# A change to a kernel

A Trainium2 kernel in Tile. Each change is traced through the code before it is run; then its result is given, and at the end why.

## The inputs

From the reference program:

~~~python
kernel_name = 'mk_adj_resnorm_d2_adj_256_610800'
def setup_inputs(seed: int = 0):
    np.random.seed(seed)
    _w = jnp.asarray
    def _rec_inputs():
        import jax
        import jax.numpy as jnp
        _gk = jax.random.key(seed)
        x = -0.0005207 + 1.001 * jax.random.normal(jax.random.fold_in(_gk, 1), (8, 2048, 256), jnp.float32)
        _a = jax.random.bernoulli(jax.random.fold_in(_gk, 2), 0.0078125, (2048, 2048))
        _a = jnp.logical_or(_a, jnp.swapaxes(_a, -1, -2))
        _a = jnp.logical_or(_a, jnp.eye(2048, dtype=bool))
        adj = _a.astype(jnp.int32)
        return x, adj
    x, adj = _rec_inputs()
    def _L0_gnn_setup():
        import jax, jax.numpy as jnp
        import numpy as np
        import math
        CHUNK = 256
        NUM_HEADS = 4
        EPS = 1e-05
        key = jax.random.key(seed)
        ks = jax.random.split(key, 12)
        B, N, F = (4, 2048, 256)
        x = jax.random.normal(ks[0], (B, N, F), dtype=jnp.float32)
        adj_matrix = jax.random.randint(ks[1], (N, N), 0, 2, dtype=jnp.int32)
        s = 1.0 / math.sqrt(F)
        Wq = jax.random.normal(ks[2], (F, F), dtype=jnp.float32) * s
        bq = jnp.zeros((F,), dtype=jnp.float32)
        Wk = jax.random.normal(ks[3], (F, F), dtype=jnp.float32) * s
        bk = jnp.zeros((F,), dtype=jnp.float32)
        Wv = jax.random.normal(ks[4], (F, F), dtype=jnp.float32) * s
        bv = jnp.zeros((F,), dtype=jnp.float32)
        Wo = jax.random.normal(ks[5], (F, F), dtype=jnp.float32) * s
        bo = jnp.zeros((F,), dtype=jnp.float32)
        gamma = jnp.ones((F,), dtype=jnp.float32)
        beta = jnp.zeros((F,), dtype=jnp.float32)
        return {'x': x, 'adj_matrix': adj_matrix, 'Wq': Wq, 'bq': bq, 'Wk': Wk, 'bk': bk, 'Wv': Wv, 'bv': bv, 'Wo': Wo, 'bo': bo, 'gamma': gamma, 'beta': beta}
    _L0_gnn_all = _L0_gnn_setup()
    _L0_gnn_in = {k: v for k, v in _L0_gnn_all.items() if k in ('Wq', 'bq', 'Wk', 'bk', 'Wv', 'bv', 'Wo', 'bo', 'gamma', 'beta', )}
    del _L0_gnn_all
    def _L1_gnn_setup():
        import jax, jax.numpy as jnp
        import numpy as np
        B, N, IN_F = (8, 1024, 256)
        N_H, D_F = (4, 64)
        NEG_SLOPE = 0.2
        key = jax.random.key(seed)
        k1, k2, k3, k4 = jax.random.split(key, 4)
        h = jax.random.normal(k1, (B, N, IN_F), dtype=jnp.float32)
        adj = jax.random.randint(k2, (N, N), 0, 2, dtype=jnp.int32)
        W = jax.random.normal(k3, (IN_F, N_H * D_F), dtype=jnp.float32) * IN_F ** (-0.5)
        a = jax.random.normal(k4, (N_H, 2 * D_F), dtype=jnp.float32) * D_F ** (-0.5)
        return {'h': h, 'adj': adj, 'W': W, 'a': a}
    _L1_gnn_all = _L1_gnn_setup()
    _L1_gnn_in = {k: v for k, v in _L1_gnn_all.items() if k in ('W', 'a', )}
    del _L1_gnn_all
    return {
        "x": x,
        "adj": adj,
        "L0_gnn_Wq": _L0_gnn_in["Wq"],
        "L0_gnn_bq": _L0_gnn_in["bq"],
        "L0_gnn_Wk": _L0_gnn_in["Wk"],
        "L0_gnn_bk": _L0_gnn_in["bk"],
        "L0_gnn_Wv": _L0_gnn_in["Wv"],
        "L0_gnn_bv": _L0_gnn_in["bv"],
        "L0_gnn_Wo": _L0_gnn_in["Wo"],
        "L0_gnn_bo": _L0_gnn_in["bo"],
        "L0_gnn_gamma": _L0_gnn_in["gamma"],
        "L0_gnn_beta": _L0_gnn_in["beta"],
        "L1_gnn_W": _L1_gnn_in["W"],
        "L1_gnn_a": _L1_gnn_in["a"],
    }
~~~

## The kernel

This version passes the check below. Parts that the changes do not touch are left out, as marked.

~~~python
from contextlib import ExitStack
import concourse.bass as bass
import concourse.tile as tile
from concourse import mybir
from concourse.masks import make_identity
from concourse._compat import with_exitstack
F32 = mybir.dt.float32
BF16 = mybir.dt.bfloat16
I32 = mybir.dt.int32
I8 = mybir.dt.int8
U8 = mybir.dt.uint8
AF = mybir.ActivationFunctionType
ALU = mybir.AluOpType
AX = mybir.AxisListType
P = 128
CH = 512
# ... lines 17 to 36 left out
):
    nc = tc.nc
    B, N, F = x.shape
    H, D = a_src.shape
    NT = N // P
    NCH = N // CH
    KC = F // P
    HP = H // 2
    D1 = D + 1
    EPS = 1e-5
    SLOPE = 0.2
    CHUNK = 256
    NK = N // CHUNK
    KT = CHUNK // P
    QT = CH // P
    CLIP = 10.0 * 8.0
    FAR = 100.0
    BANKS = (8, 8)
    PIECES = (6, 5, 5)
    assert D == 64 and KC == HP and 2 * D == P and sum(BANKS) == NT
    SQ = 32
    QS = HP * NK
# ... lines 59 to 64 stand in the diff
    STEP = TILES // SLOTS
    LATE = 18
    WIDE = max(BANKS)
    JG = 2
    AHEAD_E = 3
    n_banks = WIDE // QT
# ... lines 71 to 86 stand in the diff
                mybir.EngineType.PE,
                mybir.EngineType.Activation,
                mybir.EngineType.DVE,
                mybir.EngineType.Pool,
                mybir.EngineType.SP,
            }
        )
# ... lines 94 to 106 stand in the diff
    vaug = big.tile([P, NT, H, D1], F32, tag="vaug", name="vaug")
    clipD = [tc.dram_tile([P, NT, CH], I8, name=f"clipD{q}") for q in range(NCH)]
    edgeD = [tc.dram_tile([P, NT, n * P], U8, name=f"edgeD{m}") for m, n in enumerate(BANKS)]
    rowD = tc.dram_tile([B, H, N], F32, name="rowD")
    x1D = tc.dram_tile([B, N, F], F32, name="x1D")
    ctxD = tc.dram_tile([B, N, F], F32, name="ctxD")
# ... lines 113 to 124 left out
    def row(ap, name):
# ... lines 126 to 140 left out
    nhalf = consts.tile([P, QT], F32, tag="nhalf", name="nhalf")
# ... lines 142 to 148 left out
    def finish_constants():
        for k, a_sb in enumerate(aa):
            for c in range(KC):
                wa = small.tile([P, F], F32, tag="ee", name="wa")
                nc.vector.tensor_mul(wa, w1_sb[:, c, :F], a_sb)
                nc.vector.tensor_reduce(
                    w1_sb[:, c, F + k * H : F + (k + 1) * H],
                    wa.rearrange("p (h d) -> p h d", h=H),
# ... lines 157 to 163 stand in the diff
                lhsT=bv_sb[:, c : c + 1].to_broadcast([P, P]),
                rhs=wo_sb[:, c, :],
                start=(c == 0),
                stop=(c == KC - 1),
# ... lines 168 to 176 left out
    class Masks:
        def __init__(self):
            self.pieces = [
                (QT * q + u, m) for q in range(NCH) for m in range(len(PIECES)) for u in range(QT)
            ]
            self.raw, self.bits, self.done = [], [], []
            self.next = 0
        def step(self):
            send()
            if self.next < len(self.pieces):
# ... lines 187 to 192 left out
                self.raw.append((t, m, araw))
                self.next += 1
            if self.bits:
                t, m, ab = self.bits.pop(0)
                self.turn(t, m, ab)
# ... lines 198 to 204 stand in the diff
            return self.next < len(self.pieces) or self.raw or self.bits
        def turn(self, t, m, ab):
            n, j0 = PIECES[m], sum(PIECES[:m])
            pm = one_bank([P, max(PIECES), P], "pm", BF16)
            for k in range(n):
# ... lines 210 to 216 stand in the diff
            at = (t - FIRST[mi]) * P
            def stores():
                nc.sync.dma_start(
                    out=clipD[q][:, j0 : j0 + n, u * P : (u + 1) * P], in_=clip[:, :n]
                )
                nc.sync.dma_start(out=edgeD[mi][:, j0 : j0 + n, at : at + P], in_=edge[:, :n])
            outgoing.append(stores)
# ... lines 224 to 226 left out
        t = blocks.tile([P, QT, F], F32, tag="xb", name=name)
        nc.sync.dma_start(out=t, in_=by_node(x, b, g))
        return t
    def load_squares(dst, src):
        for c in range(src.shape[1] // P):
            for a in range(P // SQ):
                f0 = c * P + a * SQ
                nc.sync.dma_start(
# ... lines 235 to 250 stand in the diff
                nc.tensor.transpose(
                    pt[:, c, k * P : (k + 1) * P], src[:, k, c * P : (c + 1) * P], identf
                )
        copy(dst, pt)
        return dst
    def project(b, g):
        cols = slice(g * CH, (g + 1) * CH)
        st = {}
        def load():
            st["x"] = load_turned(x, b, g, "xp") if b else load_x(b, g, "xp")
        def turn():
            if b:
                st["xT"] = turned(st["x"], "xT")
            else:
                st["xT"] = transposed(st["x"], "xT", nc.vector.tensor_copy)
        def linear(dst, w, bias, apart=False):
# ... lines 267 to 284 left out
        def values():
            pv = two_banks([P, QT, F], "pv")
            for u in range(QT):
                for kc in range(KC):
                    nc.tensor.matmul(
                        pv[:, u, :],
                        lhsT=st["xT"][:, kc, u * P : (u + 1) * P],
                        rhs=wv_sb[:, kc, :],
                        start=(kc == 0),
                        stop=(kc == KC - 1),
                    )
            nc.scalar.copy(
                vaug[:, QT * g : QT * (g + 1), :, :D],
                pv.rearrange("p t (h d) -> p t h d", h=H),
            )
        return [
            load,
            turn,
            lambda: linear(kT, wk_sb, bk_sb),
            values,
            lambda: linear(qT, wq_sb, bq_sb, b > 0 and g == NCH - 1),
# ... lines 306 to 368 stand in the diff
        del probs[s]
        rd = small.tile([P, 2, QT, 1], F32, tag="rd", name="rd")
        nc.vector.reciprocal(rd, raw[:, :, :, D:D1])
        if c == 0:
            accs[q, hp] = small.tile([P, QT, 2, D], F32, tag="acc", name="acc")
        accv = accs[q, hp].rearrange("p t k d -> p k t d")
        part = accv
        if c:
            part = small.tile([P, 2, QT, D], F32, tag="part", name="part", bufs=1)
        nc.gpsimd.tensor_mul(part, raw[:, :, :, :D], rd.to_broadcast([P, 2, QT, D]))
        if c:
            nc.gpsimd.tensor_add(accv, accv, part)
    sums = {}
# ... lines 382 to 387 left out
    def load_context(b, q, hp):
        t = small.tile([P, 1, CH], F32, tag="ctx", name="ctx", bufs=1)
        load_squares(t, ctxD[b, q * CH : (q + 1) * CH, hp * P : (hp + 1) * P])
        sums[q, hp] = t
    def turn_context(q, hp):
# ... lines 393 to 399 stand in the diff
            )
        nc.scalar.copy(qT[:, hp, q * CH : (q + 1) * CH], pt)
    class Norm:
        def __init__(self, src, name):
            self.src, self.name = src, name
            self.mv = small.tile([P, QT, 2], F32, tag="mv", name="mv_" + name)
        def stats(self, ks):
            sts = []
            for k in ks:
                st = small.tile([P, 6], F32, tag="st", name="st_" + self.name, bufs=4)
                nc.vector.bn_stats(st, self.src[:, k, :])
                sts.append(st)
            for k, st in zip(ks, sts):
                nc.vector.bn_aggr(self.mv[:, k, :], st)
            if ks[-1] == QT - 1:
                self.rs = small.tile([P, QT], F32, tag="rs", name="rs_" + self.name)
                self.off = small.tile([P, QT], F32, tag="off", name="off_" + self.name)
                nc.vector.tensor_scalar(self.rs, self.mv[:, :, 1], EPS, None, ALU.add)
# ... lines 418 to 423 stand in the diff
                    dst[:, k, :],
                    self.src[:, k, :],
                    AF.Identity,
                    bias=self.off[:, k : k + 1],
                    scale=self.rs[:, k : k + 1],
                )
    class Between:
# ... lines 431 to 449 stand in the diff
                    for z in parts:
                        nc.tensor.matmul(
                            po[z, k, :],
                            lhsT=qT[:, c, t * P + z.start : t * P + z.stop],
                            rhs=wo_sb[:, c, :],
                            start=(c == 0),
                            stop=(c == KC - 1),
                        )
            self.po = po
        def add(self, us):
            here = slice(us[0], us[0] + len(us))
# ... lines 461 to 477 stand in the diff
            self.x1T = transposed(self.y, "x1T")
        def values(self, us, parts=HALVES):
            n, t = len(us), QT * self.g + us[0]
            pw = two_banks([P, n, CH], "pw")
            for k, u in enumerate(us):
                for c in range(KC):
                    for z in parts:
                        nc.tensor.matmul(
# ... lines 486 to 489 left out
                            stop=(c == KC - 1),
                        )
            nc.scalar.copy(
                self.waug[:, t : t + n, :, :D],
                pw[:, :, :F].rearrange("p k (h d) -> p k h d", h=H),
            )
# ... lines 496 to 541 stand in the diff
        topb = top.unsqueeze(2).to_broadcast([P, H, NT])
        ed = small.tile([P, H, NT], F32, tag="ed", name="ed", bufs=1)
        gd = small.tile([P, H, NT], F32, tag="gd", name="gd")
# ... lines 545 to 556 stand in the diff
                rhs=identf[:H, :H],
                start=True,
                stop=True,
            )
            nc.vector.tensor_copy(top, pb[:, :H])
            nc.vector.tensor_add(s, s, topb)
            nc.vector.tensor_scalar(s, s, FAR, None, ALU.min)
            nc.scalar.activation(s, s, AF.Exp, scale=1.0 - SLOPE)
            nc.vector.tensor_sub(d, d, topb)
            nc.vector.tensor_scalar(d, d, -FAR, None, ALU.max)
# ... lines 567 to 573 stand in the diff
            nc.scalar.dma_start(out=rowD[b].rearrange("h (t p) -> (h t) p", p=P), in_=flat)
            nc.gpsimd.tensor_copy(waug[:, :, :, D], ed.rearrange("p h t -> p t h"))
            for h in range(H):
                nc.gpsimd.tensor_mul(
                    waug[:, :, h, :D],
# ... lines 579 to 582 left out
    class Layer1:
        def __init__(self, b, gd, waug):
            self.b, self.gd, self.waug = b, gd, waug
            self.made = self.used = 0
            self.rows, self.edge, self.e = {}, {}, {}
            self.tail = []
            for k in range(AHEAD_E):
                self.load_edge(k)
            self.load_row(0)
        def load_row(self, n):
            if n < len(UNITS):
                m, h = UNITS[n]
                srow = small.tile([P, WIDE * P], F32, tag="srow", name="srow")
# ... lines 596 to 600 left out
        def load_edge(self, k):
            n, jg = k // (NT // JG), k % (NT // JG)
            if n < len(UNITS):
                m, _ = UNITS[n]
                et = edges.tile([P, JG, WIDE * P], U8, tag="et", name="et")
# ... lines 606 to 632 left out
        def use(self):
# ... lines 634 to 652 left out
            if j == NT - 1 and not (self.b == B - 1 and n == len(UNITS) - 1):
                raw = small.tile([P, WIDE, D1], F32, tag="sums", name="sums", bufs=1)
# ... lines 655 to 657 left out
        def rest(self, steps):
            for _ in range(steps):
                if self.tail and next(self.tail[0], None) is None:
                    self.tail.pop(0)
        def close(self, u, raw):
# ... lines 663 to 675 left out
            hp = raw[:, :, :D]
# ... lines 677 to 679 left out
            nc.vector.scalar_tensor_tensor(
# ... lines 681 to 685 left out
                op1=ALU.add,
            )
        def step(self):
            self.rest(1)
            for _ in range(STEP):
# ... lines 691 to 706 stand in the diff
            f = slice(0, (H - 1) * D)
            nc.vector.tensor_add(self.h[:, :, f], self.h[:, :, f], self.x[:, :, f])
        def last(self, pa):
            f = slice((H - 1) * D, F)
            dn = small.tile([P, QT, 1], F32, tag="dn", name="dn")
            nc.vector.tensor_scalar(dn, pa[:, :, D:D1], 1e-30, None, ALU.max)
            nc.vector.reciprocal(dn, dn)
            hh = small.tile([P, QT, D], F32, tag="raw", name="hh")
# ... lines 715 to 717 left out
            hp = small.tile([P, QT, D], F32, tag="acc", name="hp")
# ... lines 719 to 722 left out
            nc.vector.scalar_tensor_tensor(
                self.h[:, :, f], ee, 1.0, hp, op0=ALU.min, op1=ALU.add
            )
# ... lines 726 to 732 stand in the diff
                src, dst = self.h[:, k, :], o[:, k, :]
                if k % 2:
                    nc.vector.tensor_scalar(dst, src, rs, off, ALU.mult, ALU.add)
# ... lines 736 to 756 stand in the diff
    groups[1][0]()
    for _ in range(2):
        masks.step()
    groups[0][1]()
    for g in range(NCH):
        _, _, keys, values, queries = groups[g]
        keys()
        masks.step()
        values()
        masks.step()
        if g + 1 < NCH:
            groups[g + 1][1]()
        if g + 2 < NCH:
# ... lines 770 to 799 stand in the diff
        10: [(2, "finish")],
# ... lines 801 to 814 stand in the diff
    lower = None
    for b in range(B):
# ... lines 817 to 903 stand in the diff
        gd, fs = factors(b, sd, waug)
        group = None
        every = tuple(range(QT))
        def begin():
            nonlocal group
            group = Between(b, NCH - 1, sd, waug)
# ... lines 910 to 922 stand in the diff
            lambda: group.values((2, 3), parts),
        ]
# ... lines 925 to 941 stand in the diff
            send()
            piece()
        send()
        undone = lower.tail if lower else []
# ... lines 946 to 959 stand in the diff
        for end in ends:
            next(end, None)
def kernel(**inputs):
# ... lines 963 to 967 left out
    D = pick("L1_gnn_a").shape[1] // 2
# ... lines 969 to 998 left out
~~~

## The check

Each version is built for the chip and then run in the instruction-level simulator with its race detector on. The run must end, and the outputs must be finite and agree with the reference within bounds. A version can fail by a data race, a semaphore race, a deadlock, NaN or inf, wrong values, a read of memory that it has not written, or a refusal by the build. The simulator fills memory that was never written with NaN and refuses most reads of bytes that still belong to an earlier tile. Tile gives a tile its slot at its first write; tiles of one tag take their slots in the order in which the code first writes them, while other ready work may be reordered; a deadlock over slots is found when the kernel is built.

## Change 1, to the kernel above

~~~diff
--- before.py
+++ after.py
@@ -59,6 +59,8 @@
     HALVES = (slice(0, D), slice(D, P))
     WHOLE = (slice(0, P),)
     SLOTS = NCH * QS
+    PAIRS = SLOTS // 2
+    QP = QS // 2
     UNITS = [(m, h) for m in range(len(BANKS)) for h in range(H)]
     FIRST = [sum(BANKS[:m]) for m in range(len(BANKS))]
     TILES = len(UNITS) * NT
@@ -71,16 +73,14 @@
     assert TILES == STEP * SLOTS and NT % JG == 0 and all(n == WIDE for n in BANKS)
     consts = ctx.enter_context(tc.tile_pool(name="consts", bufs=1))
     big = ctx.enter_context(tc.tile_pool(name="big", bufs=1))
-    prp = ctx.enter_context(tc.tile_pool(name="prp", bufs=4))
+    prp = ctx.enter_context(tc.tile_pool(name="prp", bufs=7))
     ep = ctx.enter_context(tc.tile_pool(name="ep", bufs=3))
-    slabs = ctx.enter_context(tc.tile_pool(name="slabs", bufs=4))
+    slabs = ctx.enter_context(tc.tile_pool(name="slabs", bufs=2))
     edges = ctx.enter_context(tc.tile_pool(name="edges", bufs=4))
     blocks = ctx.enter_context(tc.tile_pool(name="blocks", bufs=2))
     small = ctx.enter_context(tc.tile_pool(name="small", bufs=2))
     psA = ctx.enter_context(tc.tile_pool(name="psA", bufs=1, space=bass.MemoryType.PSUM))
-    psC = ctx.enter_context(tc.tile_pool(name="psC", bufs=1, space=bass.MemoryType.PSUM))
     psL = ctx.enter_context(tc.tile_pool(name="psL", bufs=1, space=bass.MemoryType.PSUM))
-    psM = ctx.enter_context(tc.tile_pool(name="psM", bufs=1, space=bass.MemoryType.PSUM))
     ctx.enter_context(
         tc.manual_schedule(
             engines={
@@ -94,13 +94,11 @@
     )
     turn_of, bank_of = [0], [0]
     def two_banks(shape, name):
-        turn_of[0] ^= 1
+        turn_of[0] = (turn_of[0] + 1) % 3
         return psA.tile(shape, F32, tag=f"psA{turn_of[0]}", name=name)
     def one_bank(shape, name, kind=F32):
         bank_of[0] ^= 1
         return psL.tile(shape, kind, tag=f"psL{bank_of[0]}", name=name)
-    def spare_bank(shape, name):
-        return psM.tile(shape, F32, tag="psM", name=name)
     qT = big.tile([P, KC, N], F32, tag="qT", name="qT")
     kT = big.tile([P, KC, N], F32, tag="kT", name="kT")
     h1 = big.tile([P, NT, F], F32, tag="h1", name="h1")
@@ -157,7 +155,7 @@
                     AX.X,
                     ALU.add,
                 )
-        pb0 = psM.tile([P, CH], F32, tag="psM", name="pb0")
+        pb0 = two_banks([P, CH], "pb0")
         for c in range(KC):
             nc.tensor.matmul(
                 pb0[:, :F],
@@ -198,7 +196,7 @@
             if len(self.raw) > 2 or (self.raw and self.next == len(self.pieces)):
                 t, m, araw = self.raw.pop(0)
                 w = PIECES[m] * P
-                ab = small.tile([P, max(PIECES) * P], BF16, tag="hh", name="ab")
+                ab = small.tile([P, max(PIECES) * P], BF16, tag="srow", name="ab")
                 nc.vector.tensor_scalar(ab[:, :w], araw[:, :w], 0, None, ALU.not_equal)
                 self.bits.append((t, m, ab))
         def left(self):
@@ -210,7 +208,7 @@
                 nc.tensor.transpose(pm[:, k, :], ab[:, k * P : (k + 1) * P], identb)
             clip = small.tile([P, max(PIECES), P], I8, tag="ee", name="clip")
             nc.vector.tensor_scalar(clip[:, :n], pm[:, :n], 2 * CLIP, -CLIP, ALU.mult, ALU.add)
-            edge = small.tile([P, max(PIECES), P], U8, tag="hp", name="edge")
+            edge = edges.tile([P, max(PIECES), P], U8, tag="et", name="edge")
             nc.scalar.copy(edge[:, :n], pm[:, :n])
             q, u = t // QT, t % QT
             mi = max(k for k in range(len(BANKS)) if FIRST[k] <= t)
@@ -235,16 +233,21 @@
                     out=dst[a * SQ : (a + 1) * SQ, c, :].rearrange("r (k s) -> r k s", s=SQ),
                     in_=src[:, f0 : f0 + SQ].rearrange("(k r) s -> r k s", r=SQ),
                 )
-    def load_turned(dram, b, g, name):
-        t = blocks.tile([P, KC, CH], F32, tag="xb", name=name)
+    def load_turned(dram, b, g, name, t=None):
+        if t is None:
+            t = blocks.tile([P, KC, CH], F32, tag="xb", name=name)
         load_squares(t, dram[b, g * CH : (g + 1) * CH, :])
         return t
+    def turned_tile(name):
+        if name == "xT":
+            return prp.tile([P, KC, CH], F32, tag="pr", name=name)
+        return blocks.tile([P, KC, CH], F32, tag="x1T", name=name, bufs=1)
     def turned(t, name):
-        dst = blocks.tile([P, KC, CH], F32, tag="xT", name=name)
+        dst = turned_tile(name)
         nc.vector.transpose(dst.rearrange("p c n -> p (c n)"), t.rearrange("p c n -> p (c n)"))
         return dst
     def transposed(src, name, copy=nc.scalar.copy):
-        dst = blocks.tile([P, KC, CH], F32, tag="xT", name=name)
+        dst = turned_tile(name)
         pt = two_banks([P, KC, CH], "pt")
         for c in range(KC):
             for k in range(QT):
@@ -306,63 +309,69 @@
         ]
     where = [(s // QS, s % QS // NK, s % NK) for s in range(SLOTS)]
     slab_of, probs, raws, accs = {}, {}, {}, {}
-    def load_slab(s):
+    def load_slab(p):
+        q, hp, c = where[2 * p]
+        slab = slabs.tile([P, 2 * KT, CH], I8, tag="slab", name="slab")
+        nc.sync.dma_start(out=slab, in_=clipD[q][:, KT * c : KT * (c + 2), :])
+        slab_of[p] = slab
+    def unit(s, u):
         q, hp, c = where[s]
-        slab = slabs.tile([P, KT, CH], I8, tag="slab", name="slab")
-        nc.sync.dma_start(out=slab, in_=clipD[q][:, KT * c : KT * (c + 1), :])
-        slab_of[s] = slab
-    def scores(s):
-        q, hp, c = where[s]
-        slab = slab_of.pop(s)
+        t = KT * c + u
         cols = slice(q * CH, (q + 1) * CH)
-        pss = []
-        for u in range(KT):
-            t = KT * c + u
-            ps = two_banks([P, 2, CH], "ps")
+        ps = two_banks([P, 2, CH], "ps")
+        for z in range(2):
             for k in range(2):
                 rows = slice(k * D, (k + 1) * D)
                 nc.tensor.matmul(
-                    ps[:, k, :],
-                    lhsT=kT[rows, hp, t * P : (t + 1) * P],
+                    ps[z * D : (z + 1) * D, k, :],
+                    lhsT=kT[rows, hp, t * P + z * D : t * P + (z + 1) * D],
                     rhs=qT[rows, hp, cols],
                     start=True,
                     stop=True,
                 )
-            pss.append(ps)
-        probs[s] = []
-        for u in range(KT):
-            pr = prp.tile([P, 2, CH], F32, tag="pr", name="pr")
-            nc.vector.scalar_tensor_tensor(
-                pr,
-                pss[u],
-                -CLIP,
-                slab[:, u, :].unsqueeze(1).to_broadcast([P, 2, CH]),
-                op0=ALU.max,
-                op1=ALU.min,
-            )
-            probs[s].append(pr)
+        return ps
+    def evict(s, u, ps):
+        pr = prp.tile([P, 2, CH], F32, tag="pr", name="pr")
+        row = slab_of[s // 2][:, s % 2 * KT + u, :]
+        nc.vector.scalar_tensor_tensor(
+            pr,
+            ps,
+            -CLIP,
+            row.unsqueeze(1).to_broadcast([P, 2, CH]),
+            op0=ALU.max,
+            op1=ALU.min,
+        )
+        probs.setdefault(s, []).append(pr)
+    def units_of(p):
+        return [(s, u) for s in (2 * p, 2 * p + 1) for u in range(KT)]
+    def burst(p):
+        us = units_of(p)
+        pss = [unit(*us[k]) for k in range(3)]
+        evict(*us[0], pss[0])
+        pss.append(unit(*us[3]))
+        return list(zip(us, pss))[1:]
     def exps(s, u):
         pr = probs[s][u]
         nc.scalar.activation(pr, pr, AF.Exp, scale=0.125)
-    def product(s, k, spare=None):
+    def product(s):
         q, hp, c = where[s]
-        if k == 0:
-            raws[s] = small.tile([P, 2, QT, D1], F32, tag="raw", name="raw")
-        if spare:
-            pc = spare([P, QT, D1], "pc")
-        else:
-            pc = psC.tile([P, QT, D1], F32, tag="psC", name="pc")
-        for i in range(QT):
-            for u in range(KT):
-                for z in range(2):
-                    nc.tensor.matmul(
-                        pc[z * D : (z + 1) * D, i, :],
-                        lhsT=probs[s][u][:, k, i * P + z * D : i * P + (z + 1) * D],
-                        rhs=vaug[:, KT * c + u, 2 * hp + k, :],
-                        start=(u == 0),
-                        stop=(u == KT - 1),
-                    )
-        nc.scalar.copy(raws[s][:, k], pc)
+        raws[s] = small.tile([P, 2, QT, D1], F32, tag="raw", name="raw")
+        pc = two_banks([P, 2, CH], "pc")
+        for k in range(2):
+            for i in range(QT):
+                to = slice(i * D1, (i + 1) * D1)
+                for u in range(KT):
+                    for z in range(2):
+                        nc.tensor.matmul(
+                            pc[z * D : (z + 1) * D, k, to],
+                            lhsT=probs[s][u][:, k, i * P + z * D : i * P + (z + 1) * D],
+                            rhs=vaug[:, KT * c + u, 2 * hp + k, :],
+                            start=(u == 0),
+                            stop=(u == KT - 1),
+                        )
+        nc.scalar.copy(
+            raws[s].rearrange("p k i d -> p k (i d)"), pc[:, :, : QT * D1]
+        )
     def normalize(s):
         q, hp, c = where[s]
         raw = raws.pop(s)
@@ -393,7 +402,7 @@
         nc.vector.transpose(qT[:, hp, q * CH : (q + 1) * CH], sums.pop((q, hp))[:, 0, :])
     def context(q, hp):
         acc = accs.pop((q, hp))
-        pt = psM.tile([P, CH], F32, tag="psM", name="pt")
+        pt = two_banks([P, CH], "pt")
         for i in range(QT):
             nc.tensor.transpose(
                 pt[:, i * P : (i + 1) * P], acc[:, i].rearrange("p k d -> p (k d)"), identf
@@ -418,6 +427,31 @@
                 nc.vector.tensor_scalar(self.off, self.mv[:, :, 0], -1.0, None, ALU.mult)
                 nc.gpsimd.tensor_tensor(self.rs, self.rs, nhalf, ALU.pow)
                 nc.gpsimd.tensor_mul(self.off, self.off, self.rs)
+        def sums(self, ks):
+            for k in ks:
+                junk = small.tile([P, F], BF16, tag="junk", name="junk", bufs=1)
+                nc.scalar.activation(
+                    junk, self.src[:, k, :], AF.Copy, accum_out=self.mv[:, k, 0:1]
+                )
+        def centre(self):
+            self.mean = small.tile([P, QT], F32, tag="mean", name="mean_" + self.name)
+            nc.gpsimd.tensor_scalar(self.mean, self.mv[:, :, 0], -1.0 / F, None, ALU.mult)
+        def squares(self, ks):
+            for k in ks:
+                junk = small.tile([P, F], BF16, tag="junk", name="junk", bufs=1)
+                nc.scalar.activation(
+                    junk,
+                    self.src[:, k, :],
+                    AF.Square,
+                    bias=self.mean[:, k : k + 1],
+                    accum_out=self.mv[:, k, 1:2],
+                )
+        def factors(self):
+            self.rs = small.tile([P, QT], F32, tag="rs", name="rs_" + self.name)
+            self.off = small.tile([P, QT], F32, tag="off", name="off_" + self.name)
+            nc.gpsimd.tensor_scalar(self.rs, self.mv[:, :, 1], 1.0 / F, EPS, ALU.mult, ALU.add)
+            nc.gpsimd.tensor_tensor(self.rs, self.rs, nhalf, ALU.pow)
+            nc.gpsimd.tensor_mul(self.off, self.mean, self.rs)
         def apply(self, dst):
             for k in range(QT):
                 nc.scalar.activation(
@@ -431,19 +465,19 @@
         def __init__(self, b, g, sd, waug):
             self.b, self.g, self.sd, self.waug = b, g, sd, waug
             self.r = load_x(b, g, "xg")
-            self.y = blocks.tile([P, QT, F], F32, tag="y", name="y")
-        def bias(self):
+            self.y = blocks.tile([P, QT, F], F32, tag="y", name="y", bufs=1)
+        def bias(self, by):
             row = bo_sb.unsqueeze(1).to_broadcast([P, QT, F])
-            nc.vector.tensor_add(self.r, self.r, row)
-        def shift(self):
+            by.tensor_add(self.r, self.r, row)
+        def shift(self, by):
             row = beta_sb.unsqueeze(1).to_broadcast([P, QT, F])
-            nc.vector.tensor_add(self.r, self.r, row)
+            by.tensor_add(self.r, self.r, row)
         def output(self, us, parts=HALVES):
             n = len(us)
             if n == QT:
                 po = two_banks([P, QT, F], "po")
             else:
-                po = psM.tile([P, 2, F], F32, tag="psM", name="po")
+                po = two_banks([P, 2, F], "po")
             for k, u in enumerate(us):
                 t = QT * self.g + u
                 for c in range(KC):
@@ -461,17 +495,17 @@
             nc.vector.tensor_add(self.y[:, here, :], self.po, self.r[:, here, :])
             if us[0] == 0:
                 self.a = Norm(self.y, "a")
-        def scale(self):
+        def scale(self, by):
             row = gamma_sb.unsqueeze(1).to_broadcast([P, QT, F])
-            nc.vector.tensor_mul(self.y, self.y, row)
+            by.tensor_mul(self.y, self.y, row)
         def again(self):
             nc.vector.tensor_add(self.y, self.y, self.r)
             self.b2 = Norm(self.y, "b")
         def finish(self):
             self.b2.apply(self.y)
             nc.scalar.dma_start(out=by_node(x1D, self.b, self.g), in_=self.y)
-        def load(self):
-            self.t = load_turned(x1D, self.b, self.g, "x1t")
+        def load(self, t=None):
+            self.t = load_turned(x1D, self.b, self.g, "x1t", t)
         def turn(self):
             self.x1T = turned(self.t, "x1T")
         def turn_all(self):
@@ -496,46 +530,42 @@
             nc.scalar.copy(
                 self.sd[:, :, t : t + n], pw[:, :, F : F + 2 * H].rearrange("p k x -> p x k")
             )
-    AHEAD = {12: lambda o: o.load()}
-    BESIDE = {
-        1: [lambda o: o.bias()],
-        4: [lambda o: o.add((0, 1))],
-        5: [lambda o: o.add((2, 3)), lambda o: o.a.stats((0, 1))],
-        6: [lambda o: o.a.stats((2, 3)), lambda o: o.shift()],
-        8: [lambda o: o.scale()],
-        9: [lambda o: o.again(), lambda o: o.b2.stats((0, 1))],
-        10: [lambda o: o.b2.stats((2, 3))],
-        14: [lambda o: o.turn()],
+    FIRST_PAIRS = {
+        2: lambda o: o.add((0, 1)),
+        3: lambda o: o.add((2, 3)),
     }
-    BEHIND = {
-        3: lambda o: o.output((0, 1)),
-        4: lambda o: o.output((2, 3)),
-        7: lambda o: o.a.apply(o.y),
-        11: lambda o: o.finish(),
-        15: lambda o: o.values((0, 1)),
+    ON_ACT = {
+        2: lambda o: o.a.sums((0, 1)),
+        3: lambda o: o.a.sums((2, 3)),
+        4: lambda o: o.a.squares((0, 1, 2, 3)),
+        5: lambda o: o.a.apply(o.y),
+        7: lambda o: o.b2.sums((0, 1, 2, 3)),
     }
-    WIDE_BESIDE = {
-        1: [lambda o: o.bias()],
-        4: [lambda o: o.add((0, 1))],
-        5: [lambda o: o.add((2, 3))],
-        6: [lambda o: o.a.stats((0, 1))],
-        7: [lambda o: o.a.stats((2, 3))],
-        8: [lambda o: o.shift()],
-        10: [lambda o: o.scale()],
-        11: [lambda o: o.again()],
-        12: [lambda o: o.b2.stats((0, 1))],
-        13: [lambda o: o.b2.stats((2, 3))],
+    LATE_ON = {
+        1: lambda o: o.bias(nc.gpsimd),
+        3: lambda o: (o.a.centre(), o.shift(nc.gpsimd)),
+        4: lambda o: o.a.factors(),
+        5: lambda o: o.scale(nc.gpsimd),
+        6: lambda o: o.again(),
+        7: lambda o: o.b2.centre(),
     }
-    WIDE_BEHIND = {
-        3: lambda o: o.output((0, 1)),
-        4: lambda o: o.output((2, 3)),
-        8: lambda o: o.a.apply(o.y),
-        14: lambda o: o.finish(),
+    LAST_ON_PE = {
+        1: lambda o: o.output((0, 1)),
+        2: lambda o: o.output((2, 3)),
     }
-    LATER_AHEAD = {0: lambda o: o.load()}
-    LATER_BESIDE = {2: lambda o: o.turn()}
-    LATER_BEHIND = {5: lambda o: o.values((0, 1)), 7: lambda o: o.values((2, 3))}
-    BESIDE_0 = {i: steps for i, steps in BESIDE.items() if i != 14} | {15: BESIDE[14]}
+    NEXT_FIRST = {2: lambda o: o.load()}
+    NEXT_ON_ACT = {
+        0: lambda o: o.b2.squares((0, 1, 2, 3)),
+        1: lambda o: o.finish(),
+    }
+    NEXT_LATE = {
+        0: lambda o: o.b2.factors(),
+        3: lambda o: o.turn(),
+    }
+    NEXT_LAST = {
+        4: lambda o: o.values((0, 1)),
+        5: lambda o: o.values((2, 3)),
+    }
     def factors(b, sd, waug):
         s, d = sd[:, :H, :], sd[:, H:, :]
         top = small.tile([P, H], F32, tag="top", name="top")
@@ -545,12 +575,12 @@
         st = {}
         def most():
             nc.vector.tensor_reduce(top, d, AX.X, ALU.max)
-            pt = psM.tile([P, CH], F32, tag="psM", name="pt")
+            pt = two_banks([P, CH], "pt")
             nc.tensor.transpose(pt[:H, :P], top, identf)
             st["most"] = small.tile([H, 1], F32, tag="most", name="most")
             nc.vector.tensor_reduce(st["most"], pt[:H, :P], AX.X, ALU.max)
         def spread():
-            pb = psM.tile([P, CH], F32, tag="psM", name="pb")
+            pb = two_banks([P, CH], "pb")
             nc.tensor.matmul(
                 pb[:, :H],
                 lhsT=st["most"].to_broadcast([H, P]),
@@ -567,7 +597,7 @@
             nc.scalar.activation(ed, d, AF.Exp)
             nc.scalar.activation(gd, d, AF.Exp, scale=SLOPE - 1.0)
         def rows():
-            pr = psM.tile([P, CH], F32, tag="psM", name="pr1")
+            pr = two_banks([P, CH], "pr1")
             nc.tensor.transpose(pr[: H * NT, :P], s.rearrange("p h t -> p (h t)"), identf)
             flat = small.tile([H * NT, P], F32, tag="flat", name="flat", bufs=1)
             nc.scalar.copy(flat, pr[: H * NT, :P])
@@ -691,16 +721,17 @@
                 self.make()
                 self.use()
     class Close:
-        def __init__(self, b, g):
+        def __init__(self, b, g, home):
             self.b, self.g = b, g
             self.h = h1[:, QT * g : QT * (g + 1), :]
-            self.x = blocks.tile([P, QT, F], F32, tag="xb", name="x1g")
+            pool, tag, bufs = home
+            self.x = pool.tile([P, QT, F], F32, tag=tag, name="x1g", bufs=bufs)
             nc.sync.dma_start(out=self.x, in_=by_node(x1D, b, g))
-        def add(self):
-            nc.vector.tensor_add(self.h, self.h, self.x)
+        def add(self, by=nc.vector):
+            by.tensor_add(self.h, self.h, self.x)
             self.n = Norm(self.h, "c")
         def finish(self):
-            o = blocks.tile([P, QT, F], F32, tag="y", name="o")
+            o = self.x
             self.n.apply(o)
             outgoing.append(lambda: nc.sync.dma_start(out=by_node(out, self.b, self.g), in_=o))
         def add_most(self):
@@ -726,7 +757,7 @@
             self.n = Norm(self.h, "c")
             self.n.stats(tuple(range(QT)))
             yield 1
-            o = blocks.tile([P, QT, F], F32, tag="y", name="o")
+            o = self.x
             to = by_node(out, self.b, self.g)
             for k in range(QT):
                 rs, off = self.n.rs[:, k : k + 1], self.n.off[:, k : k + 1]
@@ -736,21 +767,34 @@
                     nc.sync.dma_start(out=to[:, k - 1 : k + 1, :], in_=o[:, k - 1 : k + 1, :])
                 else:
                     nc.scalar.activation(dst, src, AF.Identity, bias=off, scale=rs)
+    HOME = (blocks, "xb", 2)
+    HOME_Y = (blocks, "y", 1)
+    HOME_PR = (prp, "pr", 7)
     class Closing:
         def __init__(self, b, table):
             self.b, self.table, self.of = b, table, {}
-        def do(self, s, beside=True, behind=True):
-            for g, step in self.table.get(s, ()):
-                if step == "load" and behind:
-                    self.of[g] = Close(self.b, g)
-                elif step == "finish" and behind:
+        def do(self, s, *kinds):
+            for g, step, *more in self.table.get(s, ()):
+                if step not in kinds:
+                    continue
+                if step == "load":
+                    self.of[g] = Close(self.b, g, *more)
+                elif step == "finish":
                     self.of[g].finish()
-                elif step == "add" and beside:
-                    self.of[g].add()
-                elif step == "stats" and beside:
+                elif step == "add":
+                    self.of[g].add(*more)
+                elif step == "stats":
                     self.of[g].n.stats((0, 1, 2, 3))
                 elif step == "most":
                     self.of[g].add_most()
+                elif step == "sums":
+                    self.of[g].n.sums((0, 1, 2, 3))
+                elif step == "centre":
+                    self.of[g].n.centre()
+                elif step == "squares":
+                    self.of[g].n.squares((0, 1, 2, 3))
+                elif step == "factors":
+                    self.of[g].n.factors()
     masks = Masks()
     groups = [project(0, g) for g in range(NCH)]
     groups[0][0]()
@@ -770,30 +814,27 @@
             groups[g + 2][0]()
         queries()
         masks.step()
+        if g > 1:
+            masks.step()
         if g == 1:
             finish_constants()
-    CLOSING = {
-        -1: [(0, "load")],
-        0: [(0, "add"), (1, "load")],
-        1: [(0, "stats")],
-        2: [(0, "finish")],
-        3: [(1, "add"), (2, "load")],
-        4: [(1, "stats")],
-        5: [(1, "finish")],
-        7: [(2, "add"), (3, "load")],
-        8: [(2, "stats")],
-        10: [(2, "finish")],
-        11: [(3, "add")],
-        12: [(3, "stats")],
-        13: [(3, "finish")],
-    }
+    def closing_of(first, loads):
+        table = {}
+        for g, (i, (at, home)) in enumerate(zip(first, loads)):
+            table.setdefault(at, []).append((g, "load", home))
+            table.setdefault(i, []).append((g, "add", nc.gpsimd))
+            table.setdefault(i + 1, []).extend([(g, "sums"), (g, "centre")])
+            table.setdefault(i + 2, []).extend([(g, "squares"), (g, "factors")])
+            table.setdefault(i + 3, []).append((g, "finish"))
+        return table
+    CLOSING = closing_of((0, 1, 3, 5), ((-1, HOME), (0, HOME), (2, HOME_Y), (4, HOME)))
     CLOSING_ALONE = {
-        -1: [(0, "load"), (1, "load")],
+        -1: [(0, "load", HOME_PR), (1, "load", HOME_PR)],
         1: [(0, "add")],
         2: [(0, "stats"), (1, "add")],
         3: [(1, "stats")],
-        4: [(0, "finish"), (2, "load")],
-        5: [(1, "finish"), (3, "load")],
+        4: [(0, "finish"), (2, "load", HOME_PR)],
+        5: [(1, "finish"), (3, "load", HOME_PR)],
         7: [(2, "add")],
         8: [(2, "stats"), (3, "add")],
         9: [(3, "stats")],
@@ -801,14 +842,14 @@
         11: [(3, "finish")],
     }
     ENDING = {
-        35: [(0, "load")],
-        36: [(1, "load")],
+        35: [(0, "load", HOME_PR)],
+        36: [(1, "load", HOME_PR)],
         37: [(0, "add")],
         38: [(0, "stats")],
         39: [(1, "add")],
         40: [(0, "finish"), (1, "stats")],
         42: [(1, "finish")],
-        59: [(2, "load"), (3, "load")],
+        59: [(2, "load", HOME_PR), (3, "load", HOME_PR)],
         62: [(2, "most")],
         63: [(3, "most")],
     }
@@ -817,87 +858,95 @@
         waug = blocks.tile([P, NT, H, D1], F32, tag="waug", name="waug")
         sd = small.tile([P, 2 * H, NT], F32, tag="sd", name="sd", bufs=1)
         if b == 0:
-            for s in range(3):
-                load_slab(s)
-            scores(0)
-            for u in range(KT):
-                exps(0, u)
+            for p in range(2):
+                load_slab(p)
+            for us, ps in burst(0):
+                evict(*us, ps)
+            for us in units_of(0):
+                exps(*us)
         if lower:
             for _ in range(STEP):
                 lower.make()
         closing = Closing(b - 2, CLOSING) if b > 1 else None
         if closing:
-            closing.do(-1)
-        group = None
-        for s in range(SLOTS):
-            q, hp, c = where[s]
-            i = s % QS
+            closing.do(-1, "load")
+        group = before = None
+        for p in range(PAIRS):
+            s0, s1 = 2 * p, 2 * p + 1
+            q, i = p // QP, p % QP
+            along = lower if b + 1 < B or s0 < SLOTS - LATE else None
+            more = p + 1 < PAIRS
+            def hook(now, later):
+                if group and i in now:
+                    now[i](group)
+                if before and i in later:
+                    later[i](before)
             send()
-            if s + 3 < SLOTS:
-                load_slab(s + 3)
-            if i == 0:
-                before = group
-                group = Between(b, q - 1, sd, waug) if q else None
-                wide = 0 < q < NCH - 1
-                ahead = {} if wide else AHEAD
-                if wide:
-                    beside, behind = WIDE_BESIDE, WIDE_BEHIND
-                else:
-                    beside, behind = BESIDE if b else BESIDE_0, BEHIND
-                later_beside, after = (LATER_BESIDE, LATER_BEHIND) if q > 1 else ({}, {})
-            if before and later_beside and i in LATER_AHEAD:
-                LATER_AHEAD[i](before)
+            if p + 2 < PAIRS:
+                load_slab(p + 2)
+            if i == 0 and q:
+                before, group = group, Between(b, q - 1, sd, waug)
+            if closing:
+                closing.do(p, "load")
             if i == 1 and q:
                 load_context(b, q - 1, 1)
-            if i == QS // 2 + 1:
+            if i == QP // 2 + 1:
                 load_context(b, q, 0)
-            if group and i in ahead:
-                ahead[i](group)
-            if s == SLOTS - 3 and b + 1 < B:
+            if p == PAIRS - 2 and b + 1 < B:
                 turns = [project(b + 1, g) for g in range(NCH)]
                 turns[0].pop(0)()
-            if s:
-                normalize(s - 1)
-            if s + 1 < SLOTS:
-                scores(s + 1)
-            if s == SLOTS - 1 and b + 1 < B:
-                turns[0].pop(0)()
-            if i == 3 and q:
-                turn_context(q - 1, 1)
-            if i == QS // 2 + (6 if wide else 3):
-                turn_context(q, 0)
-            if before and i in later_beside:
-                later_beside[i](before)
-            if group:
-                for step in beside.get(i, ()):
-                    step(group)
-            elif closing:
-                closing.do(s, behind=False)
-            product(s, 0)
-            if s + 1 < SLOTS:
-                for u in range(KT):
-                    exps(s + 1, u)
-            if lower:
-                if b + 1 < B or s < SLOTS - LATE:
-                    lower.step()
-            elif masks.left():
+            if p:
+                normalize(s0 - 1)
+            hook(FIRST_PAIRS, NEXT_FIRST)
+            if more:
+                us = units_of(p + 1)
+                waiting = burst(p + 1)
+                evict(*waiting[0][0], waiting[0][1])
+                exps(*us[0])
+                exps(*us[1])
+            hook(ON_ACT, NEXT_ON_ACT)
+            if closing:
+                closing.do(p, "sums", "squares", "finish")
+            if along:
+                along.rest(1)
+                along.make()
+            if more:
+                evict(*waiting[1][0], waiting[1][1])
+                exps(*us[2])
+            if along:
+                along.use()
+                along.make()
+                along.use()
+                along.make()
+            elif not lower and masks.left():
                 masks.step()
-            if not lower:
-                product(s, 1, one_bank)
-            elif b + 1 < B or s < SLOTS - LATE:
-                product(s, 1)
-            else:
-                product(s, 1, spare_bank)
-            if before and i in after:
-                after[i](before)
+            product(s0)
+            if more:
+                evict(*waiting[2][0], waiting[2][1])
+                exps(*us[3])
+            normalize(s0)
+            if along:
+                along.rest(1)
+                along.use()
+                along.make()
+                along.use()
+            elif not lower and masks.left():
+                masks.step()
             if i == 0 and q:
                 send_context(b, q - 1, 1)
-            if i == QS // 2:
+            if i == QP // 2:
                 send_context(b, q, 0)
-            if group and i in behind:
-                behind[i](group)
-            elif closing and not q:
-                closing.do(s, beside=False)
+            if i == 1 and q:
+                turn_context(q - 1, 1)
+            if i == QP // 2 + 2:
+                turn_context(q, 0)
+            hook(LATE_ON, NEXT_LATE)
+            if closing:
+                closing.do(p, "add", "centre", "factors")
+            if p == PAIRS - 1 and b + 1 < B:
+                turns[0].pop(0)()
+            product(s1)
+            hook(LAST_ON_PE, NEXT_LAST)
         normalize(SLOTS - 1)
         send()
         before = group
@@ -910,13 +959,25 @@
         def ctx():
             context(NCH - 1, 1)
         parts = WHOLE if b + 1 < B else HALVES
+        def start_next():
+            for us, ps in burst(0):
+                evict(*us, ps)
+        early = [
+            lambda: before.b2.squares(every),
+            lambda: before.b2.factors(),
+            lambda: before.finish(),
+            lambda: before.load(ep.tile([P, KC, CH], F32, tag="e", name="x1t") if b + 1 < B else None),
+            lambda: before.turn(),
+            lambda: before.values((0, 1), parts),
+            lambda: before.values((2, 3), parts),
+        ]
         steps = [
-            lambda: group.bias(),
+            lambda: group.bias(nc.vector),
             lambda: group.output(every, parts),
             lambda: group.add(every),
-            lambda: (group.shift(), group.a.stats(every)),
+            lambda: (group.shift(nc.vector), group.a.stats(every)),
             lambda: group.a.apply(group.y),
-            lambda: (group.scale(), group.again(), group.b2.stats(every)),
+            lambda: (group.scale(nc.vector), group.again(), group.b2.stats(every)),
             lambda: group.finish(),
             lambda: group.turn_all(),
             lambda: group.values((0, 1), parts),
@@ -925,17 +986,18 @@
         if b + 1 < B:
             (k0, v0, q0), (l1, t1, k1, v1, q1), (l2, t2, k2, v2, q2), (l3, t3, k3, v3, q3) = turns
             rest = [lambda: lower.rest(1)] if lower else []
-            order = [begin, *rest, l1, *rest, lambda: before.values((2, 3), parts)]
-            order += [*rest, ctx, *rest, *rest, k0]
-            order += [steps[0], t1, steps[1], v0, steps[2], steps[3], l2, k1, steps[4], q0]
-            order += [steps[5], v1, t2, l3, steps[6], q1, steps[7], k2, steps[8], steps[9], t3, v2]
-            order += [lambda: [load_slab(s) for s in range(3)], fs[0], q2, fs[1], k3, fs[2], v3]
-            order += [lambda: scores(0), q3, lambda: [exps(0, u) for u in range(KT)]]
+            order = [begin, early[0], *rest, l1, k0, early[1], *rest, ctx, v0, steps[0], early[2], *rest]
+            order += [steps[1], t1, *rest, q0, steps[2], early[3], steps[3], *rest, k1, l2, steps[4], v1]
+            order += [steps[5], q1, early[4], t2, l3, steps[6], k2, early[5], steps[7], early[6], q2]
+            order += [steps[8], steps[9], t3, v2]
+            order += [lambda: [load_slab(p) for p in range(2)], fs[0], k3, fs[1], fs[2], v3]
+            order += [start_next, q3, lambda: [exps(*us) for us in units_of(0)]]
         else:
             step = lower.step
-            order = [begin, lambda: before.values((2, 3), parts), steps[0], step, ctx, step, steps[1], step]
-            order += [steps[2], step, steps[3], step, steps[4], step, steps[5], step, steps[6], step]
-            order += [steps[7], step, steps[8], step, steps[9], step, fs[0], step, fs[1], step, fs[2]]
+            order = [begin, early[0], step, ctx, early[1], step, steps[0], steps[1], early[2], step]
+            order += [steps[2], step, steps[3], early[3], step, steps[4], step, steps[5], early[4], step]
+            order += [steps[6], early[5], step, steps[7], early[6], step, steps[8], step, steps[9], step]
+            order += [fs[0], step, fs[1], step, fs[2]]
             order += [step] * 5
             assert sum(p is step for p in order) == LATE
         for piece in order:
@@ -946,14 +1008,14 @@
         lower = Layer1(b, gd, waug)
         lower.tail += undone
     closing, ending = Closing(B - 2, CLOSING_ALONE), Closing(B - 1, ENDING)
-    closing.do(-1)
+    closing.do(-1, "load")
     for _ in range(STEP):
         lower.make()
     for s in range(SLOTS):
         send()
         lower.step()
-        closing.do(s)
-        ending.do(s)
+        for each in (closing, ending):
+            each.do(s, "load", "add", "stats", "finish", "most")
     send()
     ends = [ending.of[2 + k].last(pa) for k, pa in enumerate(lower.pa)]
     for _ in range(3):
~~~

### Trace

**1. Diff inventory.**
- Constants: `PAIRS`, `QP` added.
- Pools: `prp` 4 to 7 buffers, `slabs` 4 to 2; psC and psM removed; psA rotates over three tags.
- `pb0`, `pt`, `pb`, `pr1`, `po` move to psA.
- Masks: `ab` takes tag "srow", `edge` takes tag "et".
- `xT` goes to "pr"; `x1T` gets its own single slot; "y" becomes single.
- Slabs cover two slots; scores become `unit`/`evict`/`burst`; `product` fills two banks.
- `Norm` gains ACT sums and squares with `accum_out`, and Pool factors.
- Between and Close tables are recast over pairs; `o = self.x`; the batch-end order is rewritten.

**2. Sizes and counts.** N=2048, F=256, H=4, so NT=16, KC=HP=2, NK=8, KT=2, QS=16, SLOTS=64, PAIRS=32, QP=8, TILES=128, STEP=2. PSUM: three psA tags of 2 banks plus two psL banks is 8, exactly full. SBUF: prp +12288, y -4096, xT -8192, x1T +4096, slabs 4·1024 against 2·2048, junk +512: about +4.7 KiB before whatever "hh" and "hp" give back. The total cannot be formed, because tiles are left out.

**3. `unit`.** For z=0,k=0 the output is `ps[0:64, 0, :]` from kT rows 0-63; z=0,k=1 goes to bank 1 from rows 64-127; z=1 repeats at partitions 64-127. Do two row tiles meet in one bank? Bank k only receives row tile k, so the PSUM page's row-tile collision is avoided. Every write is `start=True`, one 512-column bank each. The key order t*P+z*D+r lands at partition z*D+r, matching the slab.

**4. `product`.** `to` spans i*65 to (i+1)*65, ending at 260, inside bank k. Groups i run one after another; the two open together (z=0, z=1) lie in different quadrants. A later group's start clears bits of finished groups only, leaving data. K is the full 128 here. The copy `pc[:, :, : QT * D1]` matches raw as (k, i d).

**5. psA ring.** At pair p: units take A, B, C; evicting us[0] frees A for us[3]. After us[1] is evicted `product(s0)` takes B; after us[2], `product(s1)` takes C. us[3] is evicted before a possible `output` takes A. The next pair's `FIRST_PAIRS` add reads A before the burst takes B, C, A. No wait points forward.

**6. "pr" slots.** Pair p holds 4; us[0], us[1], us[2] of p+1 make 7. The eighth comes after `product(s0)`, which ends the reads of two. At p=31 there is no burst, so turned xT fits. At `start_next`, xT of group 3 (read by `q3` later) plus 4 is 5. At p=0: 4+3. `HOME_PR` peaks at four in the tail. All fit.

**7. Slabs and masks.** `load_slab(p+2)` wants the slot of slab p, last read during p-1. Slots 2p and 2p+1 share q and hp, since NK is even. Mask piece k is turned at step k+3 and stored by the next `send()`. Before batch 0 there are 2+12+2=16 steps: piece 12 is turned at step 15, stored at 16, so all of clipD0 is written. q=1 is first loaded at p=6, after 28 steps, with piece 24 turned at 27. p=14: 44 against 39; by p=22 all 51 steps have run. No load precedes its store, and edgeD is complete before Layer1.

**8. Norm on ACT.** Sum goes to mv[...,0]; mean holds -sum/F; `Square(x + bias)` sums squared deviations; rs=(ss/F+EPS)^nhalf, with nhalf's fill among the left-out lines; off=mean·rs. Does bf16 junk round the sums? The activation-table page of the Trainium skill says the accumulator adds the fp32 results, and `mv` is F32. `centre` reads only column 0, after all four k; `factors` reads column 1 after `squares`. Pool operands are all SBUF.

**9. Between.** bias i=1; turn_context(q-1,1) i=1, then output; add i=2 and 3; shift at i=3 after the last add; squares and factors 4; apply and scale 5; again 6; b2 sums and centre 7; next q: squares and factors 0, finish 1, load 2, turn 3, values 4 and 5. The single y slot: before.finish at i=1, group.add at i=2. Contexts: hp 0's last normalize is at the head of i=4, send i=4, load 5, turn 6; hp 1: send i=0, load and turn i=1.

**10. Closing and h1.** Adds at p=0,1,3,5; finishes at 3,4,6,8. Layer1 unit 0 takes 16 uses, 4 per pair, so its last use is at p=3 and its close can first run at p=4 in `along.rest(1)`, after g=1's finish there. The old last unit's tail: batch end keeps 5 rests, and g=2's add at p=3 follows 8 more, against 7 in the old order. xb: g=3's load at p=4 follows the send of g=0's output; g=1's is sent at p=5, before Between's load at p=8. y: g=2 loads at p=2, after `turn_all`.

**11. Layer1 cadence.** Per pair: 4 makes, 4 uses, 2 rests, never more than 3 made ahead, as with two old steps. In the last batch s0<46 gives 23 pairs, 46 slots, plus 18 steps: 64.

**12. Batch end, single x1T.** Order has `early[5], steps[7], early[6]`: group's x1T is first written before before's x1T is last read. A slot cycle? `turn_all` puts PE transposes in pt and then an ACT copy into x1T, which waits for `early[6]`'s matmuls. Those follow on PE and need only the old x1T and the next psA tag, whose earlier reader lies ahead of the blocked ACT copy. PE goes on, the slot frees, ACT copies, then evicts pw. This closes if order is kept per engine, as the `engines` argument suggests. It is the tightest spot.

**13. Other batch-end tiles.** xb: r in one; l1's slot is freed by t1 before l2; r is freed by steps[5] before l3. `before.load` takes an "e" slot when all 128 uses are past. Its x1D read follows `finish`. `steps[2]` writes y after `early[2]`. po stays live over q0; its reader on DVE depends on nothing later. Names `before`, `group`, `i` bind late, with the intended values.

**14. Weighing.** No certain fault appears. Remaining risks are unseen SBUF space, the `accum_out` form on Copy, and the x1T hand-over. The riskiest new access is group's x1T write, closed by `early[6]`'s matmuls running on PE ahead of the waiting ACT copy. The forecast is a pass; a slot deadlock there would be the next guess.

Verdict before the run: it passes the check (chance of passing: 77 in 100).

### Result

The version passed the check. It also gave the right result on a Trainium2 chip.

## Why change 1 passed

A near version read memory that it had not written, or went out of bounds:

~~~text
RuntimeError: Attempt to read data for DRAM tensor clipD0_93 accessed memory that's partially uninitialized
~~~

From that version to this one:

~~~diff
--- before.py
+++ after.py
@@ -815,4 +815,6 @@
         queries()
         masks.step()
+        if g > 1:
+            masks.step()
         if g == 1:
             finish_constants()
~~~

Batch 0 reads clip masks that `masks.step()` is still producing, so the step count before the pair loop is the easiest place to break.

Counting from one, a piece loaded at step n is turned at step n+3, and the `send()` of a later step or pair issues its stores. `clipD0` needs pieces 1 to 12. The two steps ahead of the projection loop and the loop itself give 2 + 12 steps, and `if g > 1: masks.step()` adds one for g=2 and one for g=3, so 16. Piece 12 is turned at step 15, and step 16's `send()` stores it.

At p=0 `load_slab(2)` reads key tiles 8 to 11. Tile 11 lies in the last piece column of `PIECES = (6, 5, 5)`, which is pieces 9 to 12, so the load finds every byte written.

With only 14 steps, pieces up to 11 are turned. The `send()` at p=0 stores piece 11, and `load_slab(2)` follows in code before piece 12 exists. That fits the message naming `clipD0_93` as partially uninitialized; the exact read is likely this one, since the message names no instruction. Slabs 0 and 1 need only pieces 1 to 8, and slab 3 at p=1 comes after two more steps.

The rule comes from the message and the stated check: a read of unwritten DRAM bytes is refused. The write-before-read order comes from the code.

The trace in hindsight. Step 7 decided it: it counts 16 steps and puts piece 12's store at step 16, which is the margin the near version lacks.

Step 2 is false in "about +4.7 KiB": its listed terms sum to 4608 bytes, 4.5 KiB. Step 6 is false in "`HOME_PR` peaks at four in the tail": in code order three are held, groups 0, 1, 2 at slot 4 and 1, 2, 3 at slot 5.

The pass settles the space left open in step 2, the `accum_out` form on `AF.Copy`, and the x1T hand-over. Step 12 rested on a guess at how the `engines` argument keeps order; steps 8 and 2 touched left-out lines.

To carry over. When a change makes a consumer load larger blocks of a DRAM scratch tensor earlier, count the producer's pipeline steps, including its turn delay and deferred store, up to the first load that touches the last piece.
